# A change to a kernel

A Trainium2 kernel in raw Bass. Each change is traced through the code before it is run; then its result is given, and at the end why.

## The inputs

From the reference program:

~~~python
kernel_name = 'mk_flamingo_gated_d1_seqx_r4_7100e9'
~~~

The reference program's inputs, by name, type and shape:

~~~text
x: float32 [32, 112, 256]
ctx_1024: float32 [32, 375, 256]
g_xattn: float32 [1]
g_ffn: float32 [1]
L0_xattn_wq: float32 [256, 256]
L0_xattn_bq: float32 [256]
L0_xattn_wk: float32 [256, 256]
L0_xattn_bk: float32 [256]
L0_xattn_wv: float32 [256, 256]
L0_xattn_bv: float32 [256]
L0_xattn_wo: float32 [256, 256]
L0_xattn_bo: float32 [256]
L0_ffn_router_w: float32 [256, 8]
L0_ffn_w1: float32 [256, 1024]
L0_ffn_b1: float32 [1024]
L0_ffn_w2: float32 [1024, 256]
L0_ffn_b2: float32 [256]
~~~

## The kernel

This version passes the check below. Parts that the changes do not touch are left out, as marked.

~~~python
from contextlib import ExitStack
import concourse.bass as bass
from concourse import mybir
F32 = mybir.dt.float32
F32R = mybir.dt.float32r
ALU = mybir.AluOpType
ACT = mybir.ActivationFunctionType
AX = mybir.AxisListType
NB, SQ, D = 32, 112, 256
SK = 375
SKP = SK + 1
NH, DH = 16, 16
NPAIR = NH // 2
FF, NE = 1024, 8
GB = 2
NG = NB // GB
TOK = GB * SQ
DC = D // 128
FC = FF // 128
KC, KN = 3, SK // 3
SCALE = float(DH) ** -0.5
EPS = 1e-5
LAG = 4
RING = 4
VW = DH + 1
HR = 3
W2_PART = 2
def stages(text):
    out, head = [], 0
    for word in text.split():
        name, _, i = word.partition(".")
        if name == "s":
            i, head = head, head + 1
        out.append((name, int(i or 0)))
    return out
ORDER = [stages(text) for text in (
    """m ks kl cl qs xl ct mt s k.0 x2t s k.1 l1 s n1 up.0 s up.1 lo.0 n2 up.2 lo.1 s up.3 lo.2 up.4 lo.3 s
       up.5 lo.4 up.6 lo.5 s up.7 lo.6 xn s rt lo.7 st.0 s rx xt st.1 v.0 st.2 s st.3 q.0 st.4 s q.1 st.5 s
       st.6 wo st.7 s st.8 s v.1 st.9 s st.10 s st.11 v.2 pv.0 pv.1 pv.2 pv.3 au""",
    """m ql ks kl cl ol ct mt s k.0 n1 s k.1 rw.0 s n2 rw.1 v.0 rw.2 s v.1 s rw.3 wo s st.0 rw.4 s st.1 rw.5
       dh.0 rw.6 st.2 s rw.7 st.3 s dn.0 st.4 s st.5 s dh.1 st.6 s st.7 dn.1 st.8 s st.9 s s st.10 s st.11
       v.2 pv.0 pv.1 pv.2 pv.3 au x2n xb""")]
SPECIAL = {k: stages(text) for k, text in (
    (-2, """l1 wk wq ct.1 cl.1 lw1 xn xt q.0 q.1 qs k.0 k.1 ks wv tg v.0 v.1 v.2"""),
    (-1, """ql kl.1 ct.1 cl.1 k.0 k.1 ks v.0 v.1 v.2"""),
    (0, """l1 xn w1 ct.1 on.1 qs kl.1 cl.1 wl xt q.0 q.1 s s s s s s s s s k.0 s s k.1 s s v.0 s s v.1 v.2 s ks
       ct on"""),
    (1, """m cl.1 kl.1 ql ks xl.1 kl ol mt s k.0 n1 s k.1 s v.0 s v.1 s v.2 s st.0 s st.1 s st.2 s st.3 s st.4 s
       st.5 s st.6 s st.7 s st.8 s st.9 s st.10 st.11 pv.0 pv.1 pv.2 pv.3 au ct on bo xb.1 xb"""),
    (2, """m cl.1 ks lw2.0 kl cl qs xl mt s k.0 l1 s k.1 s n1 s n2 s s wr s xn s ct on st.0 s xt st.1 v.0 st.2 s
       w2.0 lw2.1 st.3 q.0 st.4 s q.1 st.5 s st.6 wo st.7 s st.8 s v.1 st.9 s st.10 s st.11 v.2 pv.0 pv.1
       pv.2 pv.3 au"""),
    (3, """m ql ks w2.1 lw2.2 kl cl ol ct mt s k.0 n1 s k.1 s n2 v.0 s v.1 s wo s st.0 s st.1 st.2 s st.3 s st.4
       s st.5 s st.6 s st.7 s st.8 s w2.2 lw2.3 st.9 s s st.10 st.11 v.2 pv.0 pv.1 pv.2 pv.3 au x2n xb"""),
    (4, """m ks kl cl qs xl ct mt s k.0 s x2t s k.1 l1 s n1 w2.3 up.0 s up.1 lo.0 n2 up.2 lo.1 s up.3 lo.2 up.4
       lo.3 s up.5 lo.4 up.6 lo.5 s up.7 lo.6 xn s rt lo.7 st.0 s rx xt st.1 v.0 st.2 s st.3 q.0 st.4 s q.1
       st.5 s st.6 wo st.7 s st.8 s v.1 st.9 s st.10 st.11 v.2 pv.0 pv.1 pv.2 pv.3 au"""),
    (-3, """"""),
    (32, """m mt x2t n1 up.0 up.1 lo.0 up.2 lo.1 n2 up.3 lo.2 up.4 lo.3 up.5 lo.4 up.6 lo.5 up.7 lo.6 rt lo.7
       st.0 rx st.1 wo st.2 rw.0 rw.1 st.3 rw.2 rw.3 dh.0 st.4 rw.4 rw.5 st.5 rw.6 st.6 rw.7 st.7 dn.0 st.8
       st.9 st.10 st.11 pv.0 pv.1 pv.2 pv.3 au"""),
    (33, """n1 dh.1 n2 wo x2n dn.1 ol"""),
    (34, """x2t up.0 up.1 lo.0 up.2 lo.1 up.3 lo.2 up.4 lo.3 up.5 lo.4 up.6 lo.5 up.7 lo.6 rt rx lo.7"""),
    (35, """rw.0 rw.1 rw.2 rw.3 rw.4 rw.5 rw.6 rw.7 dh.0 dh.1 dn.0 dn.1 ol"""),
)}
def banks(order):
    users = [x for x in order if x[0] in ("k", "v", "wo", "up", "q", "dh")]
    of = {stage: n % 2 for n, stage in enumerate(users)}
    return of | {("dn", i): p for (op, i), p in of.items() if op == "dh"}
class At:
    def __init__(self, it, k):
        self.it, self.k = it, k
        self.j = k % GB
        self.ring = k % RING
        self.par = k % 2
        self.gpar = (k // GB) % 2
        self.gquad = (k // GB) % 4
        self.order = SPECIAL.get(k, ORDER[self.j])
        self.banks = banks(self.order)
        self.exists = not isinstance(it, int) or 0 <= k < NB
    def shift(self, d):
        return At(self.it, self.k + d)
    def count(self, per, off=0):
        return self.it * (8 * per) + self.k * per + off
    def group(self, per=1, off=0):
        return self.it * (8 // GB * per) + (self.k // GB) * per + off
def past(value):
    return not isinstance(value, int) or value > 0
def held(engine, passed, *waits):
    for s, v in waits:
        if past(v):
            engine.wait_ge(s, v)
            engine.sem_inc(passed, 1)
def build(nc, x, ctxT, g_xattn, g_ffn, wq, bq, wk, bk, wv, bv, wo, bo, wr, w1, b1, w2, b2, out):
    with ExitStack() as ctx:
        def sb(name, shape, dt=F32):
            return ctx.enter_context(nc.sbuf_tensor(name, shape, dt))
        def ps(name):
            return ctx.enter_context(nc.psum_tensor(name, [128, 512], F32))
        def sem(name):
            return ctx.enter_context(nc.semaphore(name))
        WQ = [sb("WQ_HI", [128, DC, D], F32R), sb("WQ_LO", [128, DC, D], F32R)]
        WK = [sb("WK_HI", [128, DC, D], F32R), sb("WK_LO", [128, DC, D], F32R)]
        WV = [sb("WV_HI", [128, DC, D], F32R), sb("WV_LO", [128, DC, D], F32R)]
        WO = sb("WO", [128, DC, D])
        WR = sb("WR", [128, DC, NE])
# ... lines 107 to 109 left out
        BQ = sb("BQ", [128, DC])
        BK = sb("BK", [128, DC])
        B1 = sb("B1", [128, FC])
        BV = sb("BV", [KN, D])
        BO = sb("BO", [SQ, D])
        B2 = sb("B2", [SQ, D])
        GATE = sb("GATE", [128, 2])
        TG = sb("TG", [128, 2])
        IDENT = sb("IDENT", [128, 128])
        MHALF = sb("MHALF", [SQ, GB])
        X = sb("X", [SQ, 4, GB, D])
        CTRAW = sb("CTRAW", [128, DC, SK])
        CT = [sb("CT_HI", [128, 2, DC, SKP], F32R), sb("CT_LO", [128, 2, DC, SKP], F32R)]
# ... lines 123 to 126 left out
        XN = sb("XN", [SQ, GB, D])
        XT = [sb("XT_HI", [128, DC, TOK], F32R), sb("XT_LO", [128, DC, TOK], F32R)]
        QHI = sb("QHI", [128, DC, TOK], F32R)
        QLO = sb("QLO", [128, DC, TOK], F32R)
        QS = sb("QS", [128, NH, RING * SQ], F32R)
        KHI = sb("KHI", [128, DC, SK], F32R)
        KLO = sb("KLO", [128, DC, SK], F32R)
        KS = sb("KS", [128, RING, NPAIR, SKP], F32R)
        VA = sb("VA", [KN, RING, KC, NH, VW])
        NEGM = sb("NEGM", [SQ, 2, NH])
        MHI = sb("MHI", [NH, SQ], F32R)
        MLO = sb("MLO", [NH, SQ], F32R)
        PROBS = sb("PROBS", [128, KC * NH * SQ])
        AU = sb("AU", [128, 4 * SQ])
        RINV = sb("RINV", [SQ, 4, 4])
        AN = sb("AN", [SQ, 4, 4, DH])
        ANT = sb("ANT", [128, DC, SQ])
# ... lines 144 to 148 left out
        HG = sb("HG", [128, HR, TOK])
        HT = [sb("HT_HI", [128, FC, TOK], F32R), sb("HT_LO", [128, FC, TOK], F32R)]
        LG = sb("LG", [SQ, GB, NE])
        SORTED = sb("SORTED", [SQ, GB, NE])
        DIFF = sb("DIFF", [SQ, GB, NE])
        ER = sb("ER", [SQ, GB, NE])
        ZR = sb("ZR", [SQ, 4, GB])
        PR = sb("PR", [SQ, GB, 2])
        WN = sb("WN", [SQ, GB, 2])
        WS = sb("WS", [SQ, GB])
        WT = sb("WT", [SQ, GB])
        KD = nc.dram_tensor("k_parts", (2, 2, NPAIR, 32, SK), F32, kind="Internal").ap()
        QD = nc.dram_tensor("q_parts", (2, 2, DC, 4, DH, TOK), F32, kind="Internal").ap()
        S_BANK = [ps("S0"), ps("S1")]
        T_BANK = [ps("T0"), ps("T1")]
        P_BANK = [ps("P0"), ps("P1")]
        OT = ps("OT")
        TR = ps("TR")
        sp_passed = sem("sp_passed")
        dve_passed = sem("dve_passed")
        pool_passed = sem("pool_passed")
# ... lines 170 to 185 left out
        ct_hi_done = sem("ct_hi_done")
        ct_lo_done = sem("ct_lo_done")
        pool_zeroed = sem("pool_zeroed")
        dve_zeroed = sem("dve_zeroed")
# ... lines 190 to 202 left out
        q_ready = sem("q_ready")
        qhi_done = sem("qhi_done")
        qlo_done = sem("qlo_done")
        qs_loaded = sem("qs_loaded")
        k_ready = sem("k_ready")
        khi_done = sem("khi_done")
        klo_done = sem("klo_done")
        ks_loaded = sem("ks_loaded")
        khi_stored = sem("khi_stored")
        klo_stored = sem("klo_stored")
        qhi_stored = sem("qhi_stored")
        qlo_stored = sem("qlo_stored")
        v_ready = sem("v_ready")
        v_done = sem("v_done")
        s_ready = sem("s_ready")
# ... lines 218 to 222 left out
        st_ready = sem("st_ready")
# ... lines 224 to 257 left out
        dn_ready = sem("dn_ready")
        y_done = sem("y_done")
        out_stored = sem("out_stored")
        QS_LOADS = 3 * 2
        N_PROJ = 1 + 2
        N_REST = 1 + 2 + 2
        TURNED = TR[:, 0:DC * TOK].rearrange("p (c n) -> p c n", c=DC)
        B2W = XN[:, 0, :]
        PT = PROBS[:, :].rearrange("p (k n) -> p k n", k=KC)
        def raw(first, chunks, width):
            return PROBS[:, first:first + chunks * width].rearrange("p (c n) -> p c n", c=chunks)
        W1_IN, WK_IN, WV_IN, WQ_IN = raw(0, DC, FF), raw(DC * FF, DC, D), raw(DC * (FF + D), DC, D), raw(DC * (FF + 2 * D), DC, D)
        W2_IN = HG[:, :, :].rearrange("p r n -> p (r n)")[:, 0:W2_PART * D].rearrange("p (c n) -> p c n", c=W2_PART)
        def w2_part(i):
            return slice(W2_PART * i, min(W2_PART * (i + 1), FC))
        SPLIT = {"wk": (WK_IN, WK, wk_loaded, wk_split), "wq": (WQ_IN, WQ, wq_loaded, wq_split),
                 "wv": (WV_IN, WV, wv_loaded, wv_split), "w1": (W1_IN, W1, w1_loaded, w1_split)}
        block = ctx.enter_context(nc.Block())
        def run(engine, step):
            for k in range(-3, NB + LAG):
                step(At(0, k))
        @block.sync
        def _(sp):
            def load(dst, src, loaded):
                sp.dma_start(dst, src).then_inc(loaded, 16)
            load(X[:, 0, :, :], x[0:GB].rearrange("j q d -> q j d"), x_loaded[0])
            load(WQ_IN, wq.rearrange("(c p) n -> p c n", p=128), wq_loaded)
            load(CTRAW[:, :, :], ctxT[0].rearrange("p (c n) -> p c n", c=DC), ct_loaded)
            load(WK_IN, wk.rearrange("(c p) n -> p c n", p=128), wk_loaded)
# ... lines 287 to 292 left out
            load(X[:, 1, :, :], x[GB:2 * GB].rearrange("j q d -> q j d"), x_loaded[1])
            def at(first, n):
                return slice(first, first + n) if isinstance(first, int) else bass.ds(sp.snap(first), n)
            def stack_q(g):
                cols = slice(GB * g.gpar * SQ, GB * (g.gpar + 1) * SQ)
                for row, part in ((0, 0), (1, 0), (2, 1)):
                    for hh in range(2):
                        r0 = 32 * row + DH * hh
                        sp.dma_start(QS[r0:r0 + DH, hh:NH:2, cols].bitcast(F32),
                                     QD[part, hh].rearrange("c p r n -> r (c p) n")).then_inc(qs_loaded, 16)
            def step(b):
                for op, i in b.order:
                    q = b.shift(-i)
                    nxt, nn, n4 = q.shift(1), q.shift(2), q.shift(4)
                    prv, ng, pg = q.shift(-1), q.shift(GB), q.shift(-LAG)
                    if op == "lw1":
                        load(W1_IN, w1.rearrange("(c p) n -> p c n", p=128), w1_loaded)
                    if op == "lw2":
# ... lines 311 to 321 left out
                    if op == "m" and prv.exists:
                        cols = slice(prv.ring * SQ, (prv.ring + 1) * SQ)
                        held(sp, sp_passed, (mhi_done, prv.count(1, 1)))
                        sp.dma_start(QS[96:97, :, cols].bitcast(F32), MHI[:, :].bitcast(F32)).then_inc(m_loaded, 16)
                        held(sp, sp_passed, (mlo_done, prv.count(1, 1)))
                        sp.dma_start(QS[97:98, :, cols].bitcast(F32), MLO[:, :].bitcast(F32)).then_inc(m_loaded, 16)
                    if op == "ql" and nxt.exists:
                        held(sp, sp_passed, (qhi_stored, nxt.group(32, 32)), (qlo_stored, nxt.group(32, 32)),
                             (st_ready, q.group(12 * GB)))
                        if q.k == -1:
                            sp.wait_ge(pool_zeroed, 3)
                            sp.wait_ge(dve_zeroed, 5)
                        stack_q(nxt)
                    if op == "ks" and nn.exists:
                        held(sp, sp_passed, (ks_loaded, nn.count(48, -48)), (khi_done, nn.count(2, 2)))
                        sp.dma_start(KD[nn.par, 0].rearrange("(c p) r n -> (p r) c n", c=DC),
                                     KHI[:, :, :].bitcast(F32)).then_inc(khi_stored, 16)
                        held(sp, sp_passed, (klo_done, nn.count(2, 2)))
                        sp.dma_start(KD[nn.par, 1].rearrange("(c p) r n -> (p r) c n", c=DC),
                                     KLO[:, :, :].bitcast(F32)).then_inc(klo_stored, 16)
                    if op == "kl" and nn.exists:
                        held(sp, sp_passed, (st_ready, nn.count(12, -36)), (khi_stored, nn.count(16, 16)))
                        for row in (0, 2):
                            sp.dma_start(KS[32 * row:32 * row + 32, nn.ring, :, 0:SK].bitcast(F32),
                                         KD[nn.par, 0].rearrange("g r n -> r g n")).then_inc(ks_loaded, 16)
                        held(sp, sp_passed, (klo_stored, nn.count(16, 16)))
                        sp.dma_start(KS[32:64, nn.ring, :, 0:SK].bitcast(F32),
                                     KD[nn.par, 1].rearrange("g r n -> r g n")).then_inc(ks_loaded, 16)
                    if op == "cl" and n4.exists:
                        src = ctxT[n4.k:n4.k + 1].rearrange("o p (c n) -> (o p) c n", c=DC)
                        held(sp, sp_passed, (ct_lo_done, n4.count(1)))
                        sp.dma_start(CTRAW[:, :, :], src).then_inc(ct_loaded, 16)
                    if op == "qs" and ng.exists:
                        held(sp, sp_passed, (qs_loaded, ng.group(QS_LOADS * 16)), (qhi_done, ng.group(DC, DC)))
                        for hh in range(2):
                            sp.dma_start(QD[0, hh].rearrange("c p r n -> (p r) c n"),
                                         QHI[64 * hh:64 * hh + 64, :, :].bitcast(F32)).then_inc(qhi_stored, 16)
                        held(sp, sp_passed, (qlo_done, ng.group(DC, DC)))
                        for hh in range(2):
                            sp.dma_start(QD[1, hh].rearrange("c p r n -> (p r) c n"),
                                         QLO[64 * hh:64 * hh + 64, :, :].bitcast(F32)).then_inc(qlo_stored, 16)
                    if op == "xl" and q.exists and q.shift(2 * GB).exists:
                        src = x[at(q.group(GB, 2 * GB), GB)].rearrange("j q d -> q j d")
                        held(sp, sp_passed, (x1_done, q.group(GB, -GB)), (xn_done, q.group(GB, GB)))
                        sp.dma_start(X[:, q.shift(2 * GB).gquad, :, :], src).then_inc(x_loaded[q.gpar], 16)
                    if op == "ol" and pg.exists:
                        dst = out[at(pg.group(GB), GB)].rearrange("j q d -> q j d")
                        held(sp, sp_passed, (y_done, pg.group(GB, 2 * GB)))
                        sp.dma_start(dst, X1[:, pg.gpar, :, :]).then_inc(out_stored, 16)
            run(sp, step)
            sp.wait_ge(out_stored, 16 * NG)
        @block.gpsimd
        def _(pool):
            pool.memset(MHALF[:, :], -0.5).then_inc(pool_zeroed, 1)
            pool.memset(VA[:, :, :, :, DH:VW], 1.0).then_inc(pool_zeroed, 1)
            pool.memset(QS[:, 0:NH // 2, :].bitcast(F32), 0.0).then_inc(pool_zeroed, 1)
            pool.memset(IDENT[:, :], 0.0).then_inc(ident_done, 1)
            pool.wait_ge(ident_done, 1)
            pool.affine_select(out=IDENT[:, :], in_=IDENT[:, :], compare_op=ALU.not_equal, fill=1.0,
                               base=0, pattern=[[-1, 128]], channel_multiplier=1).then_inc(ident_done, 1)
            pool.wait_ge(pool_zeroed, 3)
            pool.wait_ge(dve_zeroed, 3)
            converted = [0]
            def rstd(mv, ve, res, ve_sem, res_sem, n):
                pool.tensor_scalar(ve[:, :], mv[:, :, 1], EPS, None, ALU.add).then_inc(ve_sem, 1)
                pool.wait_ge(ve_sem, n)
                pool.tensor_tensor(res[:, :], ve[:, :], MHALF[:, :], ALU.pow).then_inc(res_sem, 1)
            def step(b):
                ng, lg, pg = b.shift(GB), b.shift(-GB), b.shift(-LAG)
                for op, i in b.order:
                    if op == "bo":
                        pool.wait_ge(tanh_done, 1)
                        pool.wait_ge(rest_loaded, 16 * N_REST)
                        pool.tensor_scalar(BO[:, :], BO[:, :], TG[0:SQ, 0:1], None, ALU.mult).then_inc(bo_done, 1)
                        pool.wait_ge(bo_done, 1)
                    if op == "ct" and b.shift(3 - i).exists:
                        n3 = b.shift(3 - i)
                        held(pool, pool_passed, (v_ready, n3.shift(-2).count(3, 3)), (ct_loaded, n3.count(16, 16)))
                        pool.tensor_copy(CT[0][:, n3.par, :, 0:SK], CTRAW[:, :, :]).then_inc(ct_hi_done, 1)
                        pool.wait_ge(ct_hi_done, n3.count(1, 1))
                        pool.tensor_tensor(CT[1][:, n3.par, :, 0:SK], CTRAW[:, :, :],
                                           CT[0][:, n3.par, :, 0:SK].bitcast(F32), ALU.subtract).then_inc(ct_lo_done, 1)
                        converted[0] = n3.k + 1
                    if op == "on":
                        slot = b.k + 1 - i
                        pool.wait_ge(ct_lo_done, converted[0])
                        pool.memset(KS[96:98, slot, :, :].bitcast(F32), 1.0).then_inc(ones_done, 1)
                        pool.wait_ge(ones_done, slot + 1)
                    if op == "lo" and pg.exists:
                        if i == 0 and past(pg.group(GB)):
                            pool.wait_ge(dn_ready, pg.group(GB))
                        pool.wait_ge(gelu_done, pg.group(FC, i + 1))
                        pool.tensor_copy(HT[0][:, i, :], HG[:, i % HR, :]).then_inc(hthi_done, 1)
                        pool.wait_ge(hthi_done, pg.group(FC, i + 1))
                        pool.tensor_tensor(HT[1][:, i, :], HG[:, i % HR, :], HT[0][:, i, :].bitcast(F32),
                                           ALU.subtract).then_inc(htlo_done, 1)
                    if op == "l1" and ng.exists:
                        held(pool, pool_passed, (mv1_done, ng.group(GB, GB)))
                        rstd(MV1[:, :], VE1, RSTD1, ve1_done, rstd1_done, ng.group(1, 1))
                    if op == "x2n" and lg.exists:
                        held(pool, pool_passed, (mv2_done, lg.group(GB, GB)))
                        rstd(MV2[:, lg.gpar], VE2, RSTD2, ve2_done, rstd2_done, lg.group(1, 1))
                    if op == "rw" and i == 7 and pg.exists:
                        for t in range(GB):
                            held(pool, pool_passed, (wt_done, pg.group(1, 1)), (x1b_done, pg.group(GB, t)))
                            pool.tensor_scalar(B2W, B2[:, :], WT[:, t:t + 1], None, ALU.mult).then_inc(b2w_done, 1)
                            pool.wait_ge(b2w_done, pg.group(GB, t + 1))
                            pool.tensor_tensor(X1[:, pg.gpar, t, :], X1[:, pg.gpar, t, :], B2W,
                                               ALU.add).then_inc(x1b_done, 1)
                    if op == "xb" and b.shift(1 - 2 * i).exists:
                        nxt = b.shift(1 - 2 * i)
                        held(pool, pool_passed, (xn_done, nxt.group(GB, GB)))
                        pool.tensor_tensor(X[:, nxt.gquad, :, :], X[:, nxt.gquad, :, :],
                                           BO[:, :].unsqueeze(1).to_broadcast([SQ, GB, D]), ALU.add).then_inc(xb_done, 1)
            run(pool, step)
        @block.scalar
        def _(act):
            def step(b):
# ... lines 440 to 443 left out
                for stage in b.order:
                    op, i = stage
                    bank = P_BANK[b.banks.get(stage, 0)]
                    if op in SPLIT:
                        raw_in, parts, loaded, split = SPLIT[op]
                        act.wait_ge(loaded, 16)
                        act.activation(parts[0][:, :, :], raw_in, ACT.Copy).then_inc(split, 1)
                    if op == "w2":
                        part = w2_part(i)
                        act.wait_ge(w2_loaded, 16 * (i + 1))
                        act.activation(W2[0][:, part, :], W2_IN[:, 0:part.stop - part.start, :],
                                       ACT.Copy).then_inc(w2_split, 1)
                    if op == "tg":
                        act.wait_ge(proj_loaded, 16 * N_PROJ)
                        act.activation(TG[:, :], GATE[:, :], ACT.Tanh).then_inc(tanh_done, 1)
                    if op == "mt" and prv.exists:
                        act.wait_ge(mt_ready, prv.count(1, 1))
                        if past(prv.count(32)):
                            act.wait_ge(m_loaded, prv.count(32))
                        act.activation(MHI[:, :], TR[0:NH, 0:SQ], ACT.Copy).then_inc(mhi_done, 1)
                    if op == "k" and nn.exists:
                        if nn.k == 0:
                            act.wait_ge(bias_loaded, 32)
                        act.wait_ge(k_ready, nn.count(2, i + 1))
                        if past(nn.count(16)):
                            act.wait_ge(khi_stored, nn.count(16))
                        act.activation(KHI[:, i, :], bank[:, 0:SK], ACT.Identity,
                                       bias=BK[:, i:i + 1]).then_inc(khi_done, 1)
                    if op == "xt" and ng.exists:
                        act.wait_ge(xt_ready, ng.group(1, 1))
                        if pg.exists:
                            act.wait_ge(lg_ready, pg.group(1, 1))
                        act.activation(XT[0][:, :, :], TURNED, ACT.Copy).then_inc(xthi_done, 1)
                    if op == "q" and ng.exists:
                        if ng.k == 0:
                            act.wait_ge(bias_loaded, 32)
                        act.wait_ge(q_ready, ng.group(DC, i + 1))
                        if past(ng.group(32)):
                            act.wait_ge(qhi_stored, ng.group(32))
                        act.activation(QHI[:, i, :], bank[:, 0:TOK], ACT.Identity,
                                       bias=BQ[:, i:i + 1]).then_inc(qhi_done, 1)
                    if op == "st" and prv.exists:
                        pp, k = i // KC, i % KC
                        if prv.k == 0 and i == 0:
                            for split in (wk_split, wq_split, wv_split, w1_split):
                                act.wait_ge(split, 2)
                        act.wait_ge(st_ready, prv.count(12, i + 1))
                        if past(prv.count(4, pp - 3)):
                            act.wait_ge(pv_done, prv.count(4, pp - 3))
# ... lines 493 to 521 left out
        def _(dve):
            dve.memset(KS[:, :, :, SK:SKP].bitcast(F32), 0.0).then_inc(dve_zeroed, 1)
            for part in CT:
                dve.memset(part[:, :, :, SK:SKP].bitcast(F32), 0.0).then_inc(dve_zeroed, 1)
            dve.memset(QS[:, NH // 2:NH, :].bitcast(F32), 0.0).then_inc(dve_zeroed, 1)
            dve.memset(OT[:, :], 0.0).then_inc(dve_zeroed, 1)
            dve.memset(ZR[:, :, :], 0.0).then_inc(lg_done, 1)
            dve.memset(WT[:, :], 0.0).then_inc(y_done, GB)
            dve.wait_ge(lg_done, 1)
            dve.wait_ge(y_done, GB)
            dve.wait_ge(dve_zeroed, 5)
            def step(b):
                nn, prv, pp2 = b.shift(2), b.shift(-1), b.shift(-2)
                ng, lg, pg = b.shift(GB), b.shift(-GB), b.shift(-LAG)
                for stage in b.order:
# ... lines 537 to 543 left out
                    if op == "w2":
                        part = w2_part(i)
                        dve.wait_ge(w2_split, 2 * i + 1)
                        dve.tensor_tensor(W2[1][:, part, :], W2_IN[:, 0:part.stop - part.start, :],
                                          W2[0][:, part, :].bitcast(F32), ALU.subtract).then_inc(w2_split, 1)
                    if op == "tg":
                        dve.wait_ge(tanh_done, 1)
# ... lines 551 to 562 left out
                    if op == "s" and b.exists:
                        dve.wait_ge(s_ready, b.count(16, i + 1))
                        if i == 0 and past(b.count(1, -1)):
                            dve.wait_ge(mt_ready, b.count(1, -1))
                        dve.tensor_reduce(NEGM[:, b.par, i:i + 1], S_BANK[i % 2][0:SQ, 0:SK], AX.X, ALU.max,
                                          negate=True).then_inc(max_done, 1)
                    if op == "k" and nn.exists:
                        if nn.k == 0:
                            dve.wait_ge(bias_loaded, 32)
                        dve.wait_ge(khi_done, nn.count(2, i + 1))
                        if past(nn.count(16)):
                            dve.wait_ge(klo_stored, nn.count(16))
                        dve.scalar_tensor_tensor(out=KLO[:, i, :], in0=bank[:, 0:SK], scalar=BK[:, i:i + 1],
                                                 in1=KHI[:, i, :].bitcast(F32), op0=ALU.add,
                                                 op1=ALU.subtract).then_inc(klo_done, 1)
                    if op == "q" and ng.exists:
                        if ng.k == 0:
                            dve.wait_ge(bias_loaded, 32)
                        dve.wait_ge(qhi_done, ng.group(DC, i + 1))
                        if past(ng.group(32)):
                            dve.wait_ge(qlo_stored, ng.group(32))
                        dve.scalar_tensor_tensor(out=QLO[:, i, :], in0=bank[:, 0:TOK],
                                                 scalar=BQ[:, i:i + 1], in1=QHI[:, i, :].bitcast(F32),
                                                 op0=ALU.add, op1=ALU.subtract).then_inc(qlo_done, 1)
                    if op == "v" and nn.exists:
                        dve.wait_ge(v_ready, nn.count(3, i + 1))
                        if i == 0 and past(nn.count(4, -12)):
                            dve.wait_ge(pv_done, nn.count(4, -12))
                        dve.tensor_tensor(VA[:, nn.ring, i, :, 0:DH],
                                          bank[0:KN, 0:D].rearrange("p (h d) -> p h d", h=NH),
                                          BV[:, :].rearrange("p (h d) -> p h d", h=NH), ALU.add).then_inc(v_done, 1)
                    if op == "n1" and pp2.exists:
                        turned = TR[0:SQ, 0:512].rearrange("p (s j e) -> p s j e", s=4, j=4)
                        dve.wait_ge(ot_turned, pp2.count(1, 1))
                        dve.reciprocal(RINV[:, :, :], turned[:, :, :, DH]).then_inc(rinv_done, 1)
                        dve.wait_ge(rinv_done, pp2.count(1, 1))
                        if past(pp2.count(1)):
# ... lines 600 to 603 left out
                    if op == "wo" and pp2.exists:
# ... lines 605 to 615 left out
                        if pp2.j == 0:
                            held(dve, dve_passed, (x2n_done, pp2.group(GB, -GB)))
                        dve.bn_aggr(MV2[:, pp2.gpar, pp2.j, :], BST2[:, pp2.j, :]).then_inc(mv2_done, 1)
                    if op == "l1" and ng.exists:
                        dve.wait_ge(x_loaded[ng.gpar], ng.it * (8 // GB // 2 * 16) + ng.k // GB // 2 * 16 + 16)
                        for t in range(GB):
                            dve.bn_stats(BST1[:, t, :], X[:, ng.gquad, t, :]).then_inc(stats1_done, 1)
# ... lines 623 to 693 left out
        def _(pe):
            pe.wait_ge(dve_zeroed, 3)
            pe.wait_ge(ident_done, 2)
            last = {0: [], 1: [], "TR": []}
            def take(bank, read_sem, value):
                for s, n in last[bank]:
                    pe.wait_ge(s, n)
                last[bank] = [(read_sem, value)]
            def exact(out, lhs, rhs, chunks=range(DC), first=0, last=DC - 1):
                for c in chunks:
                    for n, (a, w) in enumerate(((0, 0), (0, 1), (1, 0))):
                        mm = pe.matmul(out, lhs(a, c), rhs(w, c), start=(c == first and n == 0),
                                       stop=(c == last and n == 2))
                return mm
            def step(b):
                nn, prv, pp2 = b.shift(2), b.shift(-1), b.shift(-2)
                ng, pg = b.shift(GB), b.shift(-LAG)
                for stage in b.order:
                    op, i = stage
                    p = b.banks.get(stage, 0)
                    if op == "mt" and prv.exists:
                        take("TR", mlo_done, prv.count(1, 1))
                        pe.wait_ge(max_done, prv.count(16, 16))
                        pe.transpose(TR[0:NH, 0:SQ], NEGM[:, prv.par, :], IDENT[0:SQ, 0:SQ]).then_inc(mt_ready, 1)
                    if op == "s" and b.exists:
                        if i == 0:
                            if b.k == 0:
                                pe.wait_ge(pool_zeroed, 3)
                                pe.wait_ge(dve_zeroed, 5)
                            pe.wait_ge(ks_loaded, b.count(48, 48))
                            pe.wait_ge(qs_loaded, b.group(QS_LOADS * 16, QS_LOADS * 16))
                        if past(b.count(16, i - 1)):
                            pe.wait_ge(max_done, b.count(16, i - 1))
                        pe.matmul(S_BANK[i % 2][0:SQ, 0:SKP], QS[0:96, i, b.ring * SQ:(b.ring + 1) * SQ],
                                  KS[0:96, b.ring, i // 2, :], start=True, stop=True).then_inc(s_ready, 1)
                    if op == "st" and prv.exists:
                        pp, k = i // KC, i % KC
                        if i == 0:
# ... lines 732 to 736 left out
                        for r in range(2):
                            pair = 2 * pp + r
                            mm = pe.matmul(T_BANK[i % 2][0:KN, r * 2 * SQ:(r + 1) * 2 * SQ],
                                           KS[0:98, prv.ring, pair, k * KN:(k + 1) * KN],
                                           QS[0:98, 2 * pair:2 * pair + 2, prv.ring * SQ:(prv.ring + 1) * SQ],
                                           start=True, stop=True)
                        mm.then_inc(st_ready, 1)
                    if op == "pv" and prv.exists:
                        if i == 0:
# ... lines 746 to 780 left out
                    if op == "k" and nn.exists:
# ... lines 782 to 784 left out
                        if i == 0:
                            pe.wait_ge(ct_lo_done, nn.count(1, 1))
                        exact(P_BANK[p][:, 0:SKP], lambda part, c: WK[part][:, c, i * 128:(i + 1) * 128],
                              lambda part, c: CT[part][:, nn.par, c, :]).then_inc(k_ready, 1)
                    if op == "v" and nn.exists:
                        take(p, v_done, nn.count(3, i + 1))
                        if nn.k == 0:
                            pe.wait_ge(wv_split, 2)
                        exact(P_BANK[p][0:KN, 0:D], lambda part, c: CT[part][:, nn.par, c, i * KN:(i + 1) * KN],
                              lambda part, c: WV[part][:, c, :]).then_inc(v_ready, 1)
                    if op == "xt" and ng.exists:
                        take("TR", xtlo_done, ng.group(1, 1))
                        pe.wait_ge(xn_done, ng.group(GB, GB))
# ... lines 798 to 802 left out
                    if op == "q" and ng.exists:
# ... lines 804 to 807 left out
                        exact(P_BANK[p][:, 0:TOK], lambda part, c: WQ[part][:, c, i * 128:(i + 1) * 128],
                              lambda part, c: XT[part][:, c, :]).then_inc(q_ready, 1)
                    if op == "x2t" and pg.exists:
                        take("TR", x2tlo_done, pg.group(1, 1))
# ... lines 812 to 817 left out
                    if op == "up" and pg.exists:
# ... lines 819 to 822 left out
                        exact(P_BANK[p][:, 0:TOK], lambda part, c: W1[part][:, c, i * 128:(i + 1) * 128],
                              lambda part, c: XT[part][:, c, :]).then_inc(up_ready, 1)
                    if op == "rt" and pg.exists:
                        take("TR", lg_done, pg.group(1, 2))
# ... lines 827 to 849 left out
def kernel(**inputs):
# ... lines 851 to 853 left out
    def columns(v):
        return np.ascontiguousarray(np.reshape(v, (-1, 128)).T)
    def heads_apart(w):
        return np.ascontiguousarray(w.reshape(-1, DC, 4, 2, DH).transpose(0, 1, 3, 2, 4).reshape(w.shape))
# ... lines 858 to 879 left out
    aps = {n: nc.dram_tensor(f"in_{n}", v.shape, mybir.dt.from_np(v.dtype), kind="ExternalInput").ap()
           for n, v in laid.items()}
    out = nc.dram_tensor("out_y", (NB, SQ, D), F32, kind="ExternalOutput").ap()
# ... lines 883 to 886 left out
~~~

## The check

Each version is built for the chip and then run in the instruction-level simulator with its race detector on. The run must end, and the outputs must be finite and agree with the reference within bounds. A version can fail by a data race, a semaphore race, a deadlock, NaN or inf, wrong values, a read of memory that it has not written, or a refusal by the build. The simulator fills memory that was never written with NaN and refuses most reads of bytes that still belong to an earlier tile.

## Change 1, to the kernel above

~~~diff
--- before.py
+++ after.py
@@ -34,27 +34,26 @@
         out.append((name, int(i or 0)))
     return out
 ORDER = [stages(text) for text in (
-    """m ks kl cl qs xl ct mt s k.0 x2t s k.1 l1 s n1 up.0 s up.1 lo.0 n2 up.2 lo.1 s up.3 lo.2 up.4 lo.3 s
-       up.5 lo.4 up.6 lo.5 s up.7 lo.6 xn s rt lo.7 st.0 s rx xt st.1 v.0 st.2 s st.3 q.0 st.4 s q.1 st.5 s
-       st.6 wo st.7 s st.8 s v.1 st.9 s st.10 s st.11 v.2 pv.0 pv.1 pv.2 pv.3 au""",
-    """m ql ks kl cl ol ct mt s k.0 n1 s k.1 rw.0 s n2 rw.1 v.0 rw.2 s v.1 s rw.3 wo s st.0 rw.4 s st.1 rw.5
+    """m km cl xl ct mt s k.0 x2t s k.1 l1 s n1 up.0 s up.1 lo.0 n2 up.2 lo.1 s up.3 lo.2 up.4 lo.3 s up.5
+       lo.4 up.6 lo.5 s up.7 lo.6 xn s rt lo.7 st.0 s rx xt st.1 v.0 st.2 s st.3 q.0 st.4 s q.1 st.5 s st.6
+       wo st.7 s st.8 s v.1 st.9 s st.10 s st.11 v.2 pv.0 pv.1 pv.2 pv.3 au""",
+    """m qm km cl ol ct mt s k.0 n1 s k.1 rw.0 s n2 rw.1 v.0 rw.2 s v.1 s rw.3 wo s st.0 rw.4 s st.1 rw.5
        dh.0 rw.6 st.2 s rw.7 st.3 s dn.0 st.4 s st.5 s dh.1 st.6 s st.7 dn.1 st.8 s st.9 s s st.10 s st.11
        v.2 pv.0 pv.1 pv.2 pv.3 au x2n xb""")]
 SPECIAL = {k: stages(text) for k, text in (
-    (-2, """l1 wk wq ct.1 cl.1 lw1 xn xt q.0 q.1 qs k.0 k.1 ks wv tg v.0 v.1 v.2"""),
-    (-1, """ql kl.1 ct.1 cl.1 k.0 k.1 ks v.0 v.1 v.2"""),
-    (0, """l1 xn w1 ct.1 on.1 qs kl.1 cl.1 wl xt q.0 q.1 s s s s s s s s s k.0 s s k.1 s s v.0 s s v.1 v.2 s ks
-       ct on"""),
-    (1, """m cl.1 kl.1 ql ks xl.1 kl ol mt s k.0 n1 s k.1 s v.0 s v.1 s v.2 s st.0 s st.1 s st.2 s st.3 s st.4 s
+    (-2, """l1 wk wq ct.1 cl.1 lw1 xn xt q.0 q.1 wv k.0 k.1 qa tg v.0 v.1 v.2"""),
+    (-1, """w1 qm km.1 ct.1 cl.1 v.0 v.1 v.2 k.0 k.1 km"""),
+    (0, """l1 ct.1 on.1 cl.1 wl s s s xn s s xt s s s q.0 s s q.1 qm.-1 s s qa s k.0 s k.1 s s v.0 v.1 v.2 ct on"""),
+    (1, """xl.1 m km.1 cl.1 lw2.0 km ol mt s k.0 n1 s k.1 s v.0 s v.1 s v.2 s st.0 s st.1 s st.2 s st.3 s st.4 s
        st.5 s st.6 s st.7 s st.8 s st.9 s st.10 st.11 pv.0 pv.1 pv.2 pv.3 au ct on bo xb.1 xb"""),
-    (2, """m cl.1 ks lw2.0 kl cl qs xl mt s k.0 l1 s k.1 s n1 s n2 s s wr s xn s ct on st.0 s xt st.1 v.0 st.2 s
-       w2.0 lw2.1 st.3 q.0 st.4 s q.1 st.5 s st.6 wo st.7 s st.8 s v.1 st.9 s st.10 s st.11 v.2 pv.0 pv.1
-       pv.2 pv.3 au"""),
-    (3, """m ql ks w2.1 lw2.2 kl cl ol ct mt s k.0 n1 s k.1 s n2 v.0 s v.1 s wo s st.0 s st.1 st.2 s st.3 s st.4
-       s st.5 s st.6 s st.7 s st.8 s w2.2 lw2.3 st.9 s s st.10 st.11 v.2 pv.0 pv.1 pv.2 pv.3 au x2n xb"""),
-    (4, """m ks kl cl qs xl ct mt s k.0 s x2t s k.1 l1 s n1 w2.3 up.0 s up.1 lo.0 n2 up.2 lo.1 s up.3 lo.2 up.4
-       lo.3 s up.5 lo.4 up.6 lo.5 s up.7 lo.6 xn s rt lo.7 st.0 s rx xt st.1 v.0 st.2 s st.3 q.0 st.4 s q.1
-       st.5 s st.6 wo st.7 s st.8 s v.1 st.9 s st.10 st.11 v.2 pv.0 pv.1 pv.2 pv.3 au"""),
+    (2, """m cl.1 w2.0 km lw2.1 cl xl mt s k.0 l1 s k.1 s n1 s n2 s s wr s xn s ct on st.0 s xt st.1 v.0 st.2 s
+       st.3 q.0 st.4 s q.1 st.5 s st.6 wo st.7 s st.8 s v.1 st.9 s st.10 s st.11 v.2 w2.1 pv.0 pv.1 pv.2
+       pv.3 au"""),
+    (3, """m lw2.2 qm lw2.3 km cl ol ct mt s k.0 n1 s k.1 s n2 v.0 s v.1 s wo w2.2 s st.0 s st.1 st.2 s st.3 s
+       st.4 s st.5 s st.6 s st.7 s st.8 s st.9 s s w2.3 st.10 st.11 v.2 pv.0 pv.1 pv.2 pv.3 au x2n xb"""),
+    (4, """m km cl xl ct mt s k.0 s x2t s k.1 l1 s n1 up.0 s up.1 lo.0 n2 up.2 lo.1 s up.3 lo.2 up.4 lo.3 s up.5
+       lo.4 up.6 lo.5 s up.7 lo.6 xn s rt lo.7 st.0 s rx xt st.1 v.0 st.2 s st.3 q.0 st.4 s q.1 st.5 s st.6
+       wo st.7 s st.8 s v.1 st.9 s st.10 st.11 v.2 pv.0 pv.1 pv.2 pv.3 au"""),
     (-3, """"""),
     (32, """m mt x2t n1 up.0 up.1 lo.0 up.2 lo.1 n2 up.3 lo.2 up.4 lo.3 up.5 lo.4 up.6 lo.5 up.7 lo.6 rt lo.7
        st.0 rx st.1 wo st.2 rw.0 rw.1 st.3 rw.2 rw.3 dh.0 st.4 rw.4 rw.5 st.5 rw.6 st.6 rw.7 st.7 dn.0 st.8
@@ -82,6 +81,10 @@
         return At(self.it, self.k + d)
     def count(self, per, off=0):
         return self.it * (8 * per) + self.k * per + off
+    def turn(self, per):
+        return (self.k // 2 + 1) * per
+    def group_turn(self, per):
+        return (self.k // GB // 2 + 1) * per
     def group(self, per=1, off=0):
         return self.it * (8 // GB * per) + (self.k // GB) * per + off
 def past(value):
@@ -157,8 +160,6 @@
         WN = sb("WN", [SQ, GB, 2])
         WS = sb("WS", [SQ, GB])
         WT = sb("WT", [SQ, GB])
-        KD = nc.dram_tensor("k_parts", (2, 2, NPAIR, 32, SK), F32, kind="Internal").ap()
-        QD = nc.dram_tensor("q_parts", (2, 2, DC, 4, DH, TOK), F32, kind="Internal").ap()
         S_BANK = [ps("S0"), ps("S1")]
         T_BANK = [ps("T0"), ps("T1")]
         P_BANK = [ps("P0"), ps("P1")]
@@ -203,15 +204,13 @@
         q_ready = sem("q_ready")
         qhi_done = sem("qhi_done")
         qlo_done = sem("qlo_done")
-        qs_loaded = sem("qs_loaded")
+        qhi_moved = [sem("qhi_moved0"), sem("qhi_moved1")]
+        qlo_moved = [sem("qlo_moved0"), sem("qlo_moved1")]
         k_ready = sem("k_ready")
         khi_done = sem("khi_done")
         klo_done = sem("klo_done")
-        ks_loaded = sem("ks_loaded")
-        khi_stored = sem("khi_stored")
-        klo_stored = sem("klo_stored")
-        qhi_stored = sem("qhi_stored")
-        qlo_stored = sem("qlo_stored")
+        khi_moved = [sem("khi_moved0"), sem("khi_moved1")]
+        klo_moved = [sem("klo_moved0"), sem("klo_moved1")]
         v_ready = sem("v_ready")
         v_done = sem("v_done")
         s_ready = sem("s_ready")
@@ -258,7 +257,8 @@
         dn_ready = sem("dn_ready")
         y_done = sem("y_done")
         out_stored = sem("out_stored")
-        QS_LOADS = 3 * 2
+        KHI_MOVES, KLO_MOVES = 2 * 4 * 16, 4 * 16
+        QHI_MOVES, QLO_MOVES = 2 * 2 * 4 * 16, 2 * 4 * 16
         N_PROJ = 1 + 2
         N_REST = 1 + 2 + 2
         TURNED = TR[:, 0:DC * TOK].rearrange("p (c n) -> p c n", c=DC)
@@ -276,6 +276,19 @@
         def run(engine, step):
             for k in range(-3, NB + LAG):
                 step(At(0, k))
+        def move_q(engine, g, row):
+            cols = slice(GB * g.gpar * SQ, GB * (g.gpar + 1) * SQ)
+            part, moved = (QLO, qlo_moved) if row == 2 else (QHI, qhi_moved)
+            for hh in range(2):
+                for p in range(4):
+                    r0, c0 = 32 * row + DH * hh, 64 * hh + DH * p
+                    engine.dma_start(QS[r0:r0 + DH, 2 * p + hh:NH:8, cols].bitcast(F32),
+                                     part[c0:c0 + DH, :, :].bitcast(F32)).then_inc(moved[g.gpar], 16)
+        def move_k(engine, b, row):
+            part, moved = (KLO, klo_moved) if row == 1 else (KHI, khi_moved)
+            for p in range(4):
+                engine.dma_start(KS[32 * row:32 * row + 32, b.ring, p:NPAIR:4, 0:SK].bitcast(F32),
+                                 part[32 * p:32 * p + 32, :, :].bitcast(F32)).then_inc(moved[b.par], 16)
         @block.sync
         def _(sp):
             def load(dst, src, loaded):
@@ -293,13 +306,6 @@
             load(X[:, 1, :, :], x[GB:2 * GB].rearrange("j q d -> q j d"), x_loaded[1])
             def at(first, n):
                 return slice(first, first + n) if isinstance(first, int) else bass.ds(sp.snap(first), n)
-            def stack_q(g):
-                cols = slice(GB * g.gpar * SQ, GB * (g.gpar + 1) * SQ)
-                for row, part in ((0, 0), (1, 0), (2, 1)):
-                    for hh in range(2):
-                        r0 = 32 * row + DH * hh
-                        sp.dma_start(QS[r0:r0 + DH, hh:NH:2, cols].bitcast(F32),
-                                     QD[part, hh].rearrange("c p r n -> r (c p) n")).then_inc(qs_loaded, 16)
             def step(b):
                 for op, i in b.order:
                     q = b.shift(-i)
@@ -325,41 +331,26 @@
                         sp.dma_start(QS[96:97, :, cols].bitcast(F32), MHI[:, :].bitcast(F32)).then_inc(m_loaded, 16)
                         held(sp, sp_passed, (mlo_done, prv.count(1, 1)))
                         sp.dma_start(QS[97:98, :, cols].bitcast(F32), MLO[:, :].bitcast(F32)).then_inc(m_loaded, 16)
-                    if op == "ql" and nxt.exists:
-                        held(sp, sp_passed, (qhi_stored, nxt.group(32, 32)), (qlo_stored, nxt.group(32, 32)),
-                             (st_ready, q.group(12 * GB)))
-                        if q.k == -1:
+                    if op == "qm" and nxt.exists:
+                        held(sp, sp_passed, (qhi_done, nxt.group(DC, DC)), (st_ready, q.group(12 * GB)))
+                        if nxt.k == 0:
                             sp.wait_ge(pool_zeroed, 3)
                             sp.wait_ge(dve_zeroed, 5)
-                        stack_q(nxt)
-                    if op == "ks" and nn.exists:
-                        held(sp, sp_passed, (ks_loaded, nn.count(48, -48)), (khi_done, nn.count(2, 2)))
-                        sp.dma_start(KD[nn.par, 0].rearrange("(c p) r n -> (p r) c n", c=DC),
-                                     KHI[:, :, :].bitcast(F32)).then_inc(khi_stored, 16)
+                        move_q(sp, nxt, 0)
+                        if nxt.k >= 2 * GB:
+                            move_q(sp, nxt, 1)
+                            held(sp, sp_passed, (qlo_done, nxt.group(DC, DC)))
+                            move_q(sp, nxt, 2)
+                    if op == "km" and nn.exists:
+                        held(sp, sp_passed, (st_ready, nn.count(12, -36)), (khi_done, nn.count(2, 2)))
+                        move_k(sp, nn, 0)
+                        move_k(sp, nn, 2)
                         held(sp, sp_passed, (klo_done, nn.count(2, 2)))
-                        sp.dma_start(KD[nn.par, 1].rearrange("(c p) r n -> (p r) c n", c=DC),
-                                     KLO[:, :, :].bitcast(F32)).then_inc(klo_stored, 16)
-                    if op == "kl" and nn.exists:
-                        held(sp, sp_passed, (st_ready, nn.count(12, -36)), (khi_stored, nn.count(16, 16)))
-                        for row in (0, 2):
-                            sp.dma_start(KS[32 * row:32 * row + 32, nn.ring, :, 0:SK].bitcast(F32),
-                                         KD[nn.par, 0].rearrange("g r n -> r g n")).then_inc(ks_loaded, 16)
-                        held(sp, sp_passed, (klo_stored, nn.count(16, 16)))
-                        sp.dma_start(KS[32:64, nn.ring, :, 0:SK].bitcast(F32),
-                                     KD[nn.par, 1].rearrange("g r n -> r g n")).then_inc(ks_loaded, 16)
+                        move_k(sp, nn, 1)
                     if op == "cl" and n4.exists:
                         src = ctxT[n4.k:n4.k + 1].rearrange("o p (c n) -> (o p) c n", c=DC)
                         held(sp, sp_passed, (ct_lo_done, n4.count(1)))
                         sp.dma_start(CTRAW[:, :, :], src).then_inc(ct_loaded, 16)
-                    if op == "qs" and ng.exists:
-                        held(sp, sp_passed, (qs_loaded, ng.group(QS_LOADS * 16)), (qhi_done, ng.group(DC, DC)))
-                        for hh in range(2):
-                            sp.dma_start(QD[0, hh].rearrange("c p r n -> (p r) c n"),
-                                         QHI[64 * hh:64 * hh + 64, :, :].bitcast(F32)).then_inc(qhi_stored, 16)
-                        held(sp, sp_passed, (qlo_done, ng.group(DC, DC)))
-                        for hh in range(2):
-                            sp.dma_start(QD[1, hh].rearrange("c p r n -> (p r) c n"),
-                                         QLO[64 * hh:64 * hh + 64, :, :].bitcast(F32)).then_inc(qlo_stored, 16)
                     if op == "xl" and q.exists and q.shift(2 * GB).exists:
                         src = x[at(q.group(GB, 2 * GB), GB)].rearrange("j q d -> q j d")
                         held(sp, sp_passed, (x1_done, q.group(GB, -GB)), (xn_done, q.group(GB, GB)))
@@ -453,6 +444,13 @@
                         act.wait_ge(w2_loaded, 16 * (i + 1))
                         act.activation(W2[0][:, part, :], W2_IN[:, 0:part.stop - part.start, :],
                                        ACT.Copy).then_inc(w2_split, 1)
+                    if op == "qa":
+                        act.wait_ge(pool_zeroed, 3)
+                        act.wait_ge(dve_zeroed, 5)
+                        act.wait_ge(qhi_done, ng.group(DC, DC))
+                        move_q(act, ng, 1)
+                        act.wait_ge(qlo_done, ng.group(DC, DC))
+                        move_q(act, ng, 2)
                     if op == "tg":
                         act.wait_ge(proj_loaded, 16 * N_PROJ)
                         act.activation(TG[:, :], GATE[:, :], ACT.Tanh).then_inc(tanh_done, 1)
@@ -465,8 +463,9 @@
                         if nn.k == 0:
                             act.wait_ge(bias_loaded, 32)
                         act.wait_ge(k_ready, nn.count(2, i + 1))
-                        if past(nn.count(16)):
-                            act.wait_ge(khi_stored, nn.count(16))
+                        if nn.k > 0:
+                            last = nn.shift(-1)
+                            act.wait_ge(khi_moved[last.par], last.turn(KHI_MOVES))
                         act.activation(KHI[:, i, :], bank[:, 0:SK], ACT.Identity,
                                        bias=BK[:, i:i + 1]).then_inc(khi_done, 1)
                     if op == "xt" and ng.exists:
@@ -478,8 +477,9 @@
                         if ng.k == 0:
                             act.wait_ge(bias_loaded, 32)
                         act.wait_ge(q_ready, ng.group(DC, i + 1))
-                        if past(ng.group(32)):
-                            act.wait_ge(qhi_stored, ng.group(32))
+                        if ng.k > 0:
+                            last = ng.shift(-GB)
+                            act.wait_ge(qhi_moved[last.gpar], last.group_turn(QHI_MOVES))
                         act.activation(QHI[:, i, :], bank[:, 0:TOK], ACT.Identity,
                                        bias=BQ[:, i:i + 1]).then_inc(qhi_done, 1)
                     if op == "st" and prv.exists:
@@ -570,8 +570,9 @@
                         if nn.k == 0:
                             dve.wait_ge(bias_loaded, 32)
                         dve.wait_ge(khi_done, nn.count(2, i + 1))
-                        if past(nn.count(16)):
-                            dve.wait_ge(klo_stored, nn.count(16))
+                        if nn.k > 0:
+                            last = nn.shift(-1)
+                            dve.wait_ge(klo_moved[last.par], last.turn(KLO_MOVES))
                         dve.scalar_tensor_tensor(out=KLO[:, i, :], in0=bank[:, 0:SK], scalar=BK[:, i:i + 1],
                                                  in1=KHI[:, i, :].bitcast(F32), op0=ALU.add,
                                                  op1=ALU.subtract).then_inc(klo_done, 1)
@@ -579,8 +580,9 @@
                         if ng.k == 0:
                             dve.wait_ge(bias_loaded, 32)
                         dve.wait_ge(qhi_done, ng.group(DC, i + 1))
-                        if past(ng.group(32)):
-                            dve.wait_ge(qlo_stored, ng.group(32))
+                        if ng.k > 0:
+                            last = ng.shift(-GB)
+                            dve.wait_ge(qlo_moved[last.gpar], last.group_turn(QLO_MOVES))
                         dve.scalar_tensor_tensor(out=QLO[:, i, :], in0=bank[:, 0:TOK],
                                                  scalar=BQ[:, i:i + 1], in1=QHI[:, i, :].bitcast(F32),
                                                  op0=ALU.add, op1=ALU.subtract).then_inc(qlo_done, 1)
@@ -720,8 +722,10 @@
                             if b.k == 0:
                                 pe.wait_ge(pool_zeroed, 3)
                                 pe.wait_ge(dve_zeroed, 5)
-                            pe.wait_ge(ks_loaded, b.count(48, 48))
-                            pe.wait_ge(qs_loaded, b.group(QS_LOADS * 16, QS_LOADS * 16))
+                            pe.wait_ge(khi_moved[b.par], b.turn(KHI_MOVES))
+                            pe.wait_ge(klo_moved[b.par], b.turn(KLO_MOVES))
+                            pe.wait_ge(qhi_moved[b.gpar], b.group_turn(QHI_MOVES))
+                            pe.wait_ge(qlo_moved[b.gpar], b.group_turn(QLO_MOVES))
                         if past(b.count(16, i - 1)):
                             pe.wait_ge(max_done, b.count(16, i - 1))
                         pe.matmul(S_BANK[i % 2][0:SQ, 0:SKP], QS[0:96, i, b.ring * SQ:(b.ring + 1) * SQ],
@@ -788,6 +792,8 @@
                               lambda part, c: CT[part][:, nn.par, c, :]).then_inc(k_ready, 1)
                     if op == "v" and nn.exists:
                         take(p, v_done, nn.count(3, i + 1))
+                        if i == 0:
+                            pe.wait_ge(ct_lo_done, nn.count(1, 1))
                         if nn.k == 0:
                             pe.wait_ge(wv_split, 2)
                         exact(P_BANK[p][0:KN, 0:D], lambda part, c: CT[part][:, nn.par, c, i * KN:(i + 1) * KN],
~~~

### Trace

1. Hunks in order.
- ORDER and SPECIAL: `ks`/`kl`/`ql`/`qs` become `km`/`qm`, `qa` is new, `wv`, `w1`, `xn`, `lw2`, `w2` move, and at k=-1 `v` comes before `k`.
- `turn` and `group_turn` count per parity.
- DRAM buffers KD and QD go.
- Semaphores `*_stored` and `*_loaded` become `khi/klo/qhi/qlo_moved[2]`.
- Constants `KHI_MOVES`=128, `KLO_MOVES`=64, `QHI_MOVES`=256, `QLO_MOVES`=128.
- `move_q` and `move_k` copy SBUF to SBUF (KHI, KLO, QHI, QLO into KS, QS).
- SP: `stack_q` and old ops go; `qm` and `km` come.
- ACT: `qa` issues QS rows 1 and 2; KHI and QHI guards change.
- DVE: KLO and QLO guards change.
- PE: the first `s` waits on four moved semaphores; `v` gains `ct_lo_done`.

2. Address map. The old K path put partition 32p+r, chunk c, at pair 4c+p. The new one writes `p:NPAIR:4`, pairs p and p+4, from `part[32 * p:32 * p + 32, :, :]`; both sides are [32, 2, 375]. For Q the old head was hh+2(4c+p), from partition 64hh+16p+r. The new `2 * p + hh:NH:8` gives 2p+hh and 2p+hh+8, from `c0 = 64 * hh + DH * p`; both sides are [16, 2, 224]. Rows keep hi, hi, lo for Q and hi, lo, hi for K. Partitions move through dim 0 only, as the Trainium skill requires of SBUF operands of a DMA. The data are the same.

3. Counts. Each K pass has two hi rows by four DMAs by 16, 128, and 64 for lo. Q hi is 2 rows by 2 by 4 by 16 = 256, lo 128. k=0 and k=1 wait for turn 128 on their own parity, k=2 for 256, k=31 for 2048 on parity 1. Groups 0 and 1 wait for 256, group 2 for 512, group 15 for 2048. Groups 0 and 1 are shared: SP gives row 0, since `nxt.k >= 2 * GB` is false, and ACT gives rows 1 and 2. From k=4 SP gives all three. The totals match.

4. Can increments of pass k+2 fill the wait for pass k? The Trainium skill warns of two DMAs in flight on one semaphore. `km` for nn waits `khi_done` 2nn+2; ACT produced that after `act.wait_ge(khi_moved[last.par], ...)` for nn-1, and for nn-2 one stage earlier. Thus k+2's moves are issued only after k's full total. KLO has the same chain through DVE. For Q, group 2's `qhi_done` (6) follows ACT's waits for groups 0 and 1. Every wait requires the whole total, also where SP and ACT both contribute.

5. Overwrites of KHI, KLO, QHI, QLO. KHI for nn waits all 128 of nn-1, both rows. The DMA readers are therefore finished. DVE's reads of KHI for KLO are another matter: is the old value still being read? At -2 `k.0`, `k.1` use banks 0 and 1, and `v.0`, `v.1` take them again. At -1 the banks are v.0→0, v.1→1, v.2→0, k.0→1, k.1→0; then at 0 q.0→0, q.1→1 come before k. The take of each bank is printed for `v` only; those of `k` and `q` are left out in part (PE step). With takes of that form, each new `k_ready` follows the earlier KLO read. At -1 the printed `take` in `v` does this for nn=0.

6. Overwrites of KS and QS. `km` waits `st_ready` 12(nn-3): for nn=4, 12, all scores of k=0, the slot's last reader. For nn=3 it is 0, a fresh slot. `qm` at k=3 writes group 2 into columns 0 to 224 after `q.group(24)` = 24, covering k=0 and 1; at k=5, 48 covers k=2 and 3. PE's `s` matmuls precede `st` in order. `qa` writes first-use columns only. Both SP at `nxt.k == 0` and ACT in `qa` wait `pool_zeroed` 3 and `dve_zeroed` 5, so the zeroing of QS does not race.

7. Who issues what at the start? At -2 ACT runs q, k, then `qa` with ng=0, waiting `qhi_done` 2 and `qlo_done` 2. At -1 SP runs `qm` (group 0, row 0), `km.1` (nn=0), `cl.1` (n4=2), `km` (nn=1). ACT's `k.0` at -1 needs 128 on parity 0, given by `km.1`, already before it. At 0, `qm.-1` parses as i=-1, q=1, nxt=2, and waits `qhi_done` 4; `qa` has ng=2. ACT's `q.0` at 0 needs 256 on parity 0, from -2 and -1. `km.1` at 1 takes nn=2, then `km` nn=3. None of these waits closes a cycle.

8. `v` before `k` at -1. `v` reads CT for nn=1 first; the new `pe.wait_ge(ct_lo_done, nn.count(1, 1))` is 2. So the first read is covered. The reverse side: `ct` refills a CT slot after `v_ready` of n3-2 alone. For n3=3 that is `v_ready` 6, which at -1 no longer implies that the k matmuls of nn=1 have read CT[...,1]. Does anything else order it? The same `held` waits `ct_loaded` 64. The fourth load is `cl.1` at k=0, issued by SP after `km` at -1, which waited `khi_done` 4 and `klo_done` 4. `khi_done` 4 follows ACT's wait for `k_ready` 4, so both k matmul sets have finished. That chain holds; all other orders still put k before v.

9. `s` counts at 0: 3+2+3+2+2+1+1+2 = 16; at 1, 2, 3 and 4 also 16. Banks come from each order itself, so moves stay consistent.

10. Moved weights. `wv` and `w1` read disjoint parts of PROBS (2048 for w1, then three of 512), and `st` of prv.k=0 still waits all four splits; W1 has no reader before `up` at 4. The body of `lw2` is left out (kernel, step). If it waits for the preceding split, `lw2.3` at k=3 blocks SP until `w2.2`. ACT then needs `khi_moved` of 4 (`km` at 2), m of prv 1, and ctx 5 (loaded at 2), none of them behind `lw2.3`. `w2.2` needs `lw2.2`, ahead of it. No cycle. `lw2.0` at 1 fills HG before any gelu; the HG guard at `up` is not printed, and `w2.3` only came earlier.

11. X moves. `xl.1` at 1 fills gquad 2, waiting `xn_done` 2, which -2 gives. `xn` at 0 still precedes `xt`. Later `cl.1` at 2 (n4=5) needs `ct_lo_done` 5, given by `ct` at 1; `cl` (n4=6) needs 6, given by `ct` at 2, whose ctx 5 has just been loaded.

12. ACT as issuer: the Trainium skill allows plain DMAs from ACT. `qa` waits on the completions of its own activations by semaphore, and rows 1 and 2 are distinct from SP's row 0. At the tail, no `qm` or `km` target exists past k=31, and the `moved` waits concern existing passes only.

13. Weighing: no fault is found. The riskiest access is the refill of CT parity 1 for ctx 3 after the swapped `v`/`k`; it is closed by SP's `km` waiting `khi_done` ahead of `cl.1`, together with the pool's `ct_loaded` wait. What remains is the unprinted `lw2` and HG guard. The forecast is a pass.

Verdict before the run: it passes the check (chance of passing: 83 in 100).

### Result

The version passed the check.

## Why change 1 passed

A near version failed with a data race:

~~~text
RaceCondition: Single-core race (core 0)
READ(CT_HI) without proper synchronization with prior op WRITE(CT_HI) which is Pool instruction #15, but this READ is only synchronized with Pool instructions through #14.
Prior Instruction I-1528 :  PL TensorCopy out=[dt.float32r@CT_HI_set+752:[[1504, 128], [376, 2], [1, 375]]] in=[dt.float32@CTRAW_set:[[750, 128], [1, 750]]]  update:S[ct_hi_done]++1
Current Instruction I-8003 :  PE Matmult wait:S[v_done]>=3 out=[dt.float32@P0_set:[[512, 125], [1, 256]]] in=[dt.float32r@WV_HI_set:[[512, 128], [1, 256]], dt.float32r@CT_HI_set+752:[[1504, 128], [1, 125]]] start_tensor_calc=True stop_tensor_calc=False tile_size=(128, 128) tile_position=(0, 0) 
~~~

From that version to this one:

~~~diff
--- before.py
+++ after.py
@@ -44,6 +44,6 @@
     (-2, """l1 wk wq ct.1 cl.1 lw1 xn xt q.0 q.1 wv k.0 k.1 qa tg v.0 v.1 v.2"""),
     (-1, """w1 qm km.1 ct.1 cl.1 v.0 v.1 v.2 k.0 k.1 km"""),
-    (0, """l1 ct.1 on.1 cl.1 wl s s s xn s s xt s s s q.0 s s q.1 s s s k.0 s k.1 s s v.0 v.1 v.2 km ct on"""),
-    (1, """xl.1 m cl.1 lw2.0 qm km ol mt s k.0 n1 s k.1 s v.0 s v.1 s v.2 s st.0 s st.1 s st.2 s st.3 s st.4 s
+    (0, """l1 ct.1 on.1 cl.1 wl s s s xn s s xt s s s q.0 s s q.1 qm.-1 s s qa s k.0 s k.1 s s v.0 v.1 v.2 ct on"""),
+    (1, """xl.1 m km.1 cl.1 lw2.0 km ol mt s k.0 n1 s k.1 s v.0 s v.1 s v.2 s st.0 s st.1 s st.2 s st.3 s st.4 s
        st.5 s st.6 s st.7 s st.8 s st.9 s st.10 st.11 pv.0 pv.1 pv.2 pv.3 au ct on bo xb.1 xb"""),
     (2, """m cl.1 w2.0 km lw2.1 cl xl mt s k.0 l1 s k.1 s n1 s n2 s s wr s xn s ct on st.0 s xt st.1 v.0 st.2 s
@@ -338,5 +338,5 @@
                             sp.wait_ge(dve_zeroed, 5)
                         move_q(sp, nxt, 0)
-                        if nxt.k:
+                        if nxt.k >= 2 * GB:
                             move_q(sp, nxt, 1)
                             held(sp, sp_passed, (qlo_done, nxt.group(DC, DC)))
@@ -448,7 +448,7 @@
                         act.wait_ge(pool_zeroed, 3)
                         act.wait_ge(dve_zeroed, 5)
-                        act.wait_ge(qhi_done, DC)
+                        act.wait_ge(qhi_done, ng.group(DC, DC))
                         move_q(act, ng, 1)
-                        act.wait_ge(qlo_done, DC)
+                        act.wait_ge(qlo_done, ng.group(DC, DC))
                         move_q(act, ng, 2)
                     if op == "tg":
@@ -793,4 +793,6 @@
                     if op == "v" and nn.exists:
                         take(p, v_done, nn.count(3, i + 1))
+                        if i == 0:
+                            pe.wait_ge(ct_lo_done, nn.count(1, 1))
                         if nn.k == 0:
                             pe.wait_ge(wv_split, 2)
~~~

Change 1 puts `v.0 v.1 v.2 k.0 k.1` in the order at -1, so `v` is the first PE reader of CT slot 1. The passing kernel kept `k` ahead there, and its `pe.wait_ge(ct_lo_done, nn.count(1, 1))` covered the later `v`. The same wait now stands in `v` at `i == 0`: for nn=1 it asks for 2, which the pool reaches after both the `CT[0]` copy and the `CT[1]` subtract, because the pool waits on its own `ct_hi_done` between them.

The near version lacks those two lines. Its message names Pool `I-1528`, a TensorCopy into `CT_HI_set+752`, and PE `I-8003`, a matmul with `WV_HI_set` that reads `CT_HI_set+752` and waits only `S[v_done]>=3`. The offset is one slot (2 × 376), and `v_done` 3 is the take of bank P0 after `v.2` at -2. It is `v.0` at -1, which nothing but the added wait ties to the pool's write. The rule is the code's: engines order each other only by semaphores, as the Trainium skill's architecture page says.

The reverse risk, the refill of slot 1, is closed by SP: `km` at -1 waits `khi_done` 4 and `klo_done` 4 before `cl.1` loads the fourth context.

The trace in hindsight. The forecast was right. Step 8 decided it: it recounts the new wait as 2 and then follows the refill of slot 1 through `v_ready` 6, `ct_loaded` 64 and SP's `km`; both hold against the code. Step 5 rests on the left-out takes of `k` and `q`, and step 10 on the left-out body of `lw2` and the HG guard (kernel, step). The pass settles both doubts for the simulator's check only; the chip was not run.

To carry over. When a stage order is changed so that another stage becomes the first reader of a buffer, check that this stage has the producer's wait itself or comes behind one that covers the write, and that the refill's wait still covers the stage that now reads last.
